# A change to a kernel

A Trainium2 kernel in Tile for eight cores. Each change is traced through the code before it is run; then its result is given, and at the end why.

## The inputs

From the reference program:

~~~python
kernel_name = 'mk_conv_preact_d1_conv_nchw256_f8da57'
_drawn_inputs = setup_float32
def setup_float32(seed: int = 0):
    np.random.seed(seed)
    _w = jnp.asarray
    def _rec_inputs():
        import jax
        import jax.numpy as jnp
        _gk = jax.random.key(0)
        x = 7.22e-05 + 1 * jax.random.normal(jax.random.fold_in(_gk, 1), (8, 256, 64, 64), jnp.float32)
        return x
    x = _rec_inputs()
    def _L0_conv_setup():
        import jax, jax.numpy as jnp
        import numpy as np
        H = 8
        DK = 64
        L = 64
        BN_EPS = 1e-05
        def calc_reindexing_tensor(l, Lr):
            x = jnp.arange(l)[:, None, None]
            i = jnp.arange(l)[None, :, None]
            r = jnp.arange(-(Lr - 1), Lr)[None, None, :]
            return ((i - x == r) & (jnp.abs(i - x) <= Lr)).astype(jnp.float32)
        key = jax.random.key(0)
        ks = jax.random.split(key, 6)
        b, c, x, y = (8, 256, 64, 64)
        dim_hidden = H * DK
        return {'img': jax.random.normal(ks[0], (b, c, x, y), jnp.float32), 'w_qkv': jax.random.normal(ks[1], (dim_hidden * 3, c), jnp.float32) * 0.02, 'w_out': jax.random.normal(ks[2], (c, dim_hidden), jnp.float32) * 0.02, 'b_out': jnp.zeros((c,), jnp.float32), 'rel_rows': jax.random.normal(ks[3], (2 * L - 1, DK), jnp.float32), 'rel_columns': jax.random.normal(ks[4], (2 * L - 1, DK), jnp.float32), 'bn_gamma': jnp.ones((DK,), jnp.float32), 'bn_beta': jnp.zeros((DK,), jnp.float32)}
    _L0_conv_all = _L0_conv_setup()
    _L0_conv_in = {k: v for k, v in _L0_conv_all.items() if k in ('w_qkv', 'w_out', 'b_out', 'rel_rows', 'rel_columns', 'bn_gamma', 'bn_beta', )}
    del _L0_conv_all
    return {
        "x": x,
        "L0_conv_w_qkv": _L0_conv_in["w_qkv"],
        "L0_conv_w_out": _L0_conv_in["w_out"],
        "L0_conv_b_out": _L0_conv_in["b_out"],
        "L0_conv_rel_rows": _L0_conv_in["rel_rows"],
        "L0_conv_rel_columns": _L0_conv_in["rel_columns"],
        "L0_conv_bn_gamma": _L0_conv_in["bn_gamma"],
        "L0_conv_bn_beta": _L0_conv_in["bn_beta"],
    }
def setup_float32(seed=0):
    import zlib
    import numpy as np
    out = dict(_drawn_inputs(seed))
    spreads = {'L0_conv_b_out': (0.0, 0.8), 'L0_conv_bn_gamma': (1.0, 0.2), 'L0_conv_bn_beta': (0.0, 0.1)}
    factors = {}
    for name, (base, spread) in spreads.items():
        noise = np.random.default_rng([zlib.crc32(name.encode()), seed]).standard_normal(out[name].shape)
        drawn = base * np.exp(spread * noise) if base else spread * noise
        out[name] = jnp.asarray(drawn.astype(out[name].dtype))
    for name, factor in factors.items():
        out[name] = (out[name] * factor).astype(out[name].dtype)
    return out
def setup_inputs():
    return {k: jnp.asarray(v).astype(jnp.bfloat16) for k, v in setup_float32(0).items()}
~~~

## The kernel

This version passes the check below.

~~~python
from contextlib import ExitStack
import numpy as np
import concourse.bass as bass
from concourse import mybir
from concourse.libnrt import PhysicalAddress, logical_to_physical_core_id, get_dma_mask_from_physical
BF = mybir.dt.bfloat16
F32 = mybir.dt.float32
ACT = mybir.ActivationFunctionType
ALU = mybir.AluOpType
AX = mybir.AxisListType
ALL = [list(range(8))]
XC = 8
CH = [(0, 4), (4, 4)] + [(x0, 8) for x0 in range(8, 64, 8)]
def input_shard_spec():
    return {"x": (("core_a", "core_b", "hbm"), None, None, None)}
class Balance:
    def __init__(self, nc):
        self.nc = nc
        self.act = 0.0
        self.dve = 0.0
    def pick(self, cols, n=1):
        ca, cd = n * (0.833 * cols + 55), n * (1.042 * cols + 68)
        if self.act + ca <= self.dve + cd:
            self.act += ca
            return self.nc.scalar.copy
        self.dve += cd
        return self.nc.vector.tensor_copy
    def level(self):
        self.act = self.dve = 0.0
def root_of(arm):
    r = arm.logical % 8
    base = arm.logical - r
    root = PhysicalAddress.from_phys(logical_to_physical_core_id(base, arm.node_id_4), node_id=arm.node_id_4)
    mask = get_dma_mask_from_physical(arm.pa.phys, root.phys)
    tot = 0
    for rr in range(1, 8):
        sp = logical_to_physical_core_id(base + rr, arm.node_id_4)
        tot += bin(get_dma_mask_from_physical(sp, root.phys)).count("1")
    return r, root, mask, tot
def kernel(tc, ins, outs):
    nc = tc.nc
    E = mybir.EngineType
    x, out = ins["x"], outs[0]
    xv = x.rearrange("b (t p) h w -> p (b t) (h w)", p=128)
    ov = out.rearrange("b (t p) h w -> p b t (h w)", p=128)
    wqkv, wout = ins["L0_conv_w_qkv"], ins["L0_conv_w_out"]
    const_np = np.concatenate([
        np.eye(128, dtype=np.float32),
        np.kron(np.eye(16, dtype=np.float32), np.full((8, 8), 1.0 / 8, np.float32)),
        np.concatenate([np.eye(64, dtype=np.float32)] * 2, axis=0)], axis=1)
    const_d = nc.inline_tensor(const_np, name="const_c")
    with ExitStack() as es:
        P = es.enter_context(tc.sbuf_pool(name="persist", bufs=1))
        K3 = es.enter_context(tc.sbuf_pool(name="work", bufs=3))
        PS = es.enter_context(tc.tile_pool(name="ps", bufs=3, space=bass.MemoryType.PSUM))
        PA = es.enter_context(tc.tile_pool(name="pa", bufs=1, space=bass.MemoryType.PSUM))
        DR = es.enter_context(tc.tile_pool(name="dr", bufs=1, space=bass.MemoryType.DRAM))
        es.enter_context(tc.manual_schedule(engines={E.PE, E.Activation, E.DVE}))
        bal = Balance(nc)
        V, A, T, G = nc.vector, nc.scalar, nc.tensor, nc.gpsimd
        def ps2(dt=F32):
            if dt == F32:
                return PS.tile([128, 2, 512], F32, name="ps", tag="ps")
            return PS.tile([128, 2, 1024], dt, name="psb", tag="ps")
        wk_ = K3.tile([128, 4, 256], BF, name="wk_", tag="ek", bufs=2)
        wv_ = K3.tile([128, 4, 256], BF, name="wv_", tag="ek", bufs=2)
        wn = P.tile([128, 4, 256], BF, name="wn")
        const = P.tile([128, 320], F32, name="const")
        identf, grp, fold = const[:, 0:128], const[:, 128:256], const[:, 256:320]
        xs = P.tile([128, 2, 4096], BF, name="xs", tag="X")
        for lo, hi in ((0, 1024), (1024, 2048), (2048, 3072), (3072, 3584), (3584, 4096)):
            nc.sync.dma_start(out=xs[:, :, lo:hi], in_=xv[:, :, lo:hi])
        nc.sync.dma_start(out=const[:], in_=const_d[:])
        for i_, t_ in enumerate((wn, wk_, wv_)):
            nc.sync.dma_start(out=t_[:], in_=wqkv[i_ * 512:(i_ + 1) * 512, :].rearrange("(n p) c -> p n c", p=128))
        relr = P.tile([128, 2, 64], BF, name="relr")
        relc = P.tile([128, 2, 64], BF, name="relc")
        for d in range(2):
            G.dma_start(out=relr[:127, d], in_=ins["L0_conv_rel_rows"][:, :])
            G.dma_start(out=relc[:127, d], in_=ins["L0_conv_rel_columns"][:, :])
        bo = P.tile([128, 2], BF, name="bo")
        G.dma_start(out=bo[:], in_=ins["L0_conv_b_out"].rearrange("(t p) -> p t", p=128))
        won = P.tile([128, 2, 512], BF, name="won")
        G.dma_start(out=won[:], in_=wout.rearrange("(n p) c -> p n c", p=128))
        gb = P.tile([64, 2], BF, name="gb")
        G.dma_start(out=gb[:, 0:1], in_=ins["L0_conv_bn_gamma"].rearrange("(d o) -> d o", o=1))
        G.dma_start(out=gb[:, 1:2], in_=ins["L0_conv_bn_beta"].rearrange("(d o) -> d o", o=1))
        ones = P.tile([128, 128], F32, name="ones")
        V.memset(ones[:], 1.0)
        nh = P.tile([128, 2], F32, name="nh")
        V.memset(nh[:], -0.5)
        ph = P.tile([128, 2], F32, name="ph")
        V.memset(ph[:], 0.5)
        onesb = P.tile([128, 128], BF, name="onesb")
        V.memset(onesb[:], 1.0)
        rest = P.tile([128, 512], BF, name="rest", tag="g1")
        V.memset(rest[:], 0.0)
        warm = P.tile([1, 1], F32, name="warm")
        A.activation(out=warm[:], in_=ones[0:1, 0:1], func=ACT.Exp)
        ident = P.tile([128, 128], BF, name="ident")
        pw = PA.tile([128, 2, 512], F32, name="pw", tag="acc")
        for k in range(24):
            T.matmul(pw[:, k % 2], lhsT=onesb[:], rhs=rest[:], start=True, stop=True)
        xh = P.tile([128, 2, 4096], BF, name="xh")
        bst = P.tile([128, 2, 8, 6], F32, name="bst")
        sa = P.tile([128, 2, 3], F32, name="sa")
        def dstat(t, n, k):
            V.bn_stats(out=bst[:, t, n], in_=xs[:, t, k * 512:(k + 1) * 512])
        def astat(n, lo, hi):
            A.activation(out=xh[:, 1, lo:hi], in_=xs[:, 1, lo:hi], func=ACT.Identity, scale=1.0 / 4096, accum_out=sa[:, 0, n:n + 1])
            A.activation(out=xh[:, 1, lo:hi], in_=xs[:, 1, lo:hi], func=ACT.Square, scale=1.0 / 64, accum_out=sa[:, 1, n:n + 1])
        for k in (0, 1):
            dstat(0, k, k)
        for k in (0, 1):
            dstat(1, k, k)
        for k in (2, 3, 4, 5):
            dstat(0, k, k)
        astat(0, 1024, 2048)
        astat(1, 2048, 3072)
        astat(2, 3584, 4096)
        A.copy(out=ident[:], in_=identf)
        dstat(1, 2, 6)
        for k in (6, 7):
            dstat(0, k, k)
        wqT = P.tile([128, 2, 4, 2, 64], BF, name="wqT")
        ptq = ps2(BF)
        for kt in range(2):
            for n in range(4):
                T.transpose(out=ptq[:, kt, n * 128:(n + 1) * 128], in_=wn[:, n, kt * 128:(kt + 1) * 128], identity=ident[:])
        for kt in range(2):
            A.copy(out=wqT[:, kt].rearrange("p t u d -> p u t d"),
                   in_=ptq[:, kt, 0:512].rearrange("p (u t d) -> p u t d", u=2, t=4))
        mv = P.tile([128, 2, 2], F32, name="mv")
        V.bn_aggr(out=mv[:, 1], in_=bst[:, 1, 0:3].rearrange("p c s -> p (c s)"))
        V.bn_aggr(out=mv[:, 0], in_=bst[:, 0].rearrange("p c s -> p (c s)"))
        for t in (1, 0):
            V.scalar_tensor_tensor(out=mv[:, t, 1:2], in0=mv[:, t, 0:1], scalar=mv[:, t, 0:1], in1=mv[:, t, 1:2],
                                   op0=ALU.mult, op1=ALU.add)
        V.tensor_scalar(out=mv[:, 1], in0=mv[:, 1], scalar1=3.0 / 8, scalar2=None, op0=ALU.mult)
        pg = ps2()
        for n in range(3):
            T.matmul(pg[:, 0, 2:4], lhsT=grp, rhs=sa[:, :, n], start=(n == 0), stop=False)
        T.matmul(pg[:, 0, 2:4], lhsT=grp, rhs=mv[:, 1], start=False, stop=True)
        T.matmul(pg[:, 0, 0:2], lhsT=grp, rhs=mv[:, 0], start=True, stop=True)
        gm = P.tile([128, 2, 2], F32, name="gm")
        V.tensor_copy(out=gm[:].rearrange("p a b -> p (a b)"), in_=pg[:, 0, 0:4])
        gvar = P.tile([128, 2], F32, name="gvar")
        V.tensor_mul(out=gvar[:], in0=gm[:, :, 0], in1=gm[:, :, 0])
        V.tensor_sub(out=gvar[:], in0=gm[:, :, 1], in1=gvar[:])
        V.tensor_scalar(out=gvar[:], in0=gvar[:], scalar1=0.0, scalar2=1e-5, op0=ALU.max, op1=ALU.add)
        grs = P.tile([128, 2], F32, name="grs")
        G.tensor_tensor(out=grs[:], in0=gvar[:], in1=nh[:], op=ALU.pow)
        nmr = P.tile([128, 2], F32, name="nmr")
        V.scalar_tensor_tensor(out=nmr[:], in0=gm[:, :, 0], scalar=-1.0, in1=grs[:], op0=ALU.mult, op1=ALU.mult)
        def norm(eng, t, lo, hi):
            if eng is A:
                A.activation(out=xh[:, t, lo:hi], in_=xs[:, t, lo:hi], func=ACT.Identity, bias=nmr[:, t:t + 1], scale=grs[:, t:t + 1])
            else:
                V.tensor_scalar(out=xh[:, t, lo:hi], in0=xs[:, t, lo:hi], scalar1=grs[:, t:t + 1], scalar2=nmr[:, t:t + 1],
                                op0=ALU.mult, op1=ALU.add)
        norm(V, 0, 0, 512)
        norm(V, 1, 0, 512)
        norm(A, 1, 512, 1024)
        norm(V, 0, 512, 1024)
        norm(V, 0, 1024, 2048)
        norm(V, 1, 1024, 2048)
        norm(V, 0, 2048, 3072)
        norm(A, 1, 2048, 3072)
        norm(V, 0, 3072, 4096)
        norm(V, 1, 3072, 4096)
        gstd = P.tile([128, 2], F32, name="gstd")
        G.tensor_tensor(out=gstd[:], in0=gvar[:], in1=ph[:], op=ALU.pow)
        dstd = P.tile([128, 2, 256], F32, name="dstd")
        G.memset(dstd[:], 0.0)
        for t in range(2):
            G.tensor_scalar(out=dstd[:, t, t * 128:(t + 1) * 128], in0=identf, scalar1=gstd[:, t:t + 1], scalar2=None, op0=ALU.mult)
        bsum = P.tile([128, 2], F32, name="bsum")
        V.tensor_add(out=bsum[:], in0=bo[:], in1=gm[:, :, 0])
        xhy = P.tile([128, 2, 64, 64], BF, name="xhy", tag="X")
        wkvT = P.tile([128, 2, 1024], BF, name="wkvT")
        woT = P.tile([128, 4, 256], BF, name="woT")
        rT = P.tile([128, 128], BF, name="rT")
        cT_ = P.tile([128, 128], BF, name="cT_")
        q = P.tile([128, 4, 4096], BF, name="q", tag="q")
        def rel_T():
            pt = ps2(BF)
            T.transpose(out=pt[:, 0, 0:127], in_=relr[:127].rearrange("p a d -> p (a d)"), identity=ident[:127, :127])
            T.transpose(out=pt[:, 0, 128:255], in_=relc[:127].rearrange("p a d -> p (a d)"), identity=ident[:127, :127])
            V.tensor_copy(out=rT[:, 0:127], in_=pt[:, 0, 0:127])
            V.tensor_copy(out=cT_[:, 0:127], in_=pt[:, 0, 128:255])
        def wkv_T(kt):
            pt = PA.tile([128, 2, 1024], BF, name="ptw", tag="acc") if kt else ps2(BF)
            for n in range(8):
                T.transpose(out=pt[:, 0, n * 128:(n + 1) * 128],
                            in_=(wk_, wv_)[n // 4][:, n % 4, kt * 128:(kt + 1) * 128], identity=ident[:])
            A.copy(out=wkvT[:, kt], in_=pt[:, 0])
        def wo_T():
            pt = ps2(BF)
            for k in range(4):
                for o in range(2):
                    T.transpose(out=pt[:, 0, k * 256 + o * 128:k * 256 + (o + 1) * 128],
                                in_=won[:, o, k * 128:(k + 1) * 128], identity=ident[:])
            bal.pick(1024)(out=woT[:].rearrange("p k o -> p (k o)"), in_=pt[:, 0, :])
        def perm(c, t, eng):
            eng(out=xhy[:, t, c * 8:(c + 1) * 8], in_=xh[:, t].rearrange("p (i y) -> p y i", i=64)[:, c * 8:(c + 1) * 8])
        wkv_T(0)
        wkv_T(1)
        for c in range(2, 8):
            perm(c, 1, G.tensor_copy)
        for mc in range(8):
            for tp in range(2):
                pq = ps2()
                for t2 in range(2):
                    t = tp * 2 + t2
                    for kt in range(2):
                        T.matmul(pq[:, t2], lhsT=wqT[:, kt, t].rearrange("p u d -> p (u d)"),
                                 rhs=xh[:, kt, mc * 512:(mc + 1) * 512], start=(kt == 0), stop=(kt == 1))
                bal.pick(1024)(out=q[:, 2 * tp:2 * tp + 2, mc * 512:(mc + 1) * 512], in_=pq[:])
            if mc == 3:
                rel_T()
            if mc == 4:
                wo_T()
            perm(mc, 0, V.tensor_copy)
            if mc < 2:
                perm(mc, 1, A.copy)
        v = P.tile([128, 32, 4, 130], BF, name="v", tag="v")
        G.memset(v[:, :, :, 128:129], 1.0)
        Sx = P.tile([128, 32, 4, 2, 64], BF, name="Sx", tag="A")
        qv = q[:].rearrange("p t (x yp y2) -> p x y2 t yp", x=64, y2=2)
        bal.level()
        def vpart(jp):
            pv = PA.tile([128, 2, 512], F32, name="pv", tag="acc") if jp % 2 else ps2()
            for j2 in range(2):
                j = 2 * jp + j2
                for kt in range(2):
                    T.matmul(pv[:, j2], lhsT=xhy[:, kt, 2 * j:2 * j + 2].rearrange("p y i -> p (y i)"),
                             rhs=wkvT[:, kt, 512:1024], start=(kt == 0), stop=(kt == 1))
            bal.pick(1024)(out=v[:, 2 * jp:2 * jp + 2, :, 0:128], in_=pv[:].rearrange("p j (a e) -> p j a e", a=4))
        def sx(xq):
            pss = ps2()
            for x4 in range(4):
                xx = xq * 4 + x4
                for u in range(2):
                    for y2 in range(2):
                        T.matmul(pss[y2 * 64:(y2 + 1) * 64, u, x4 * 128:(x4 + 1) * 128],
                                 lhsT=rT[u * 64:(u + 1) * 64, 63 - xx:127 - xx],
                                 rhs=qv[u * 64:(u + 1) * 64, xx, y2], start=True, stop=True)
            ev = bal.pick(512, 2)
            for u in range(2):
                ev(out=Sx[:, :, :, u, xq * 4:(xq + 1) * 4].rearrange("p yp t x -> p t yp x"),
                   in_=pss[:, u].rearrange("p (x t yp) -> p t yp x", x=4, t=4))
        for jp in range(8):
            vpart(2 * jp)
            vpart(2 * jp + 1)
            sx(2 * jp)
            sx(2 * jp + 1)
        Yh = P.tile([128, 64, 258], BF, name="Yh", tag="B")
        G.memset(Yh[:, :, 0:1], 1.0)
        G.memset(Yh[:, :, 257:258], 1.0)
        spill = DR.tile([2, 64, 64, 256], BF, name="spill")
        gram = PA.tile([128, 2, 512], F32, name="gram", tag="acc")
        vv = v[:].rearrange("p j (u a) c -> p j u (a c)", u=2)
        bal.level()
        def yh(yp):
            py = ps2()
            for t in range(4):
                voff = (t // 2) * 130 + (t % 2) * 64
                for y2 in range(2):
                    h = slice(y2 * 64, (y2 + 1) * 64)
                    T.matmul(py[:, y2, t * 128:(t + 1) * 128], lhsT=Sx[h, yp, t].rearrange("p u x -> p (u x)"),
                             rhs=vv[h, yp, :, voff:voff + 64], start=True, stop=True)
            ev = bal.pick(512, 2)
            for u in range(2):
                h = slice(u * 64, (u + 1) * 64)
                ev(out=Yh[h, 2 * yp:2 * yp + 2, 1:257].rearrange("p y (t e) -> p y t e", t=4),
                   in_=py[h].rearrange("p y (t u e) -> p y t u e", t=4, u=2)[:, :, :, u, :])
            if yp % 4 == 3:
                for u in range(2):
                    y0 = 2 * (yp - 3)
                    nc.sync.dma_start(out=spill[u, y0:y0 + 8].rearrange("y x f -> x y f"),
                                      in_=Yh[u * 64:(u + 1) * 64, y0:y0 + 8, 1:257])
        def gr(yp):
            for y2 in range(2):
                y = 2 * yp + y2
                for a in range(2):
                    for u in range(2):
                        h = slice(u * 64, (u + 1) * 64)
                        T.matmul(gram[:, u, a * 129:(a + 1) * 129], lhsT=Yh[h, y, 1 + a * 128:129 + a * 128],
                                 rhs=Yh[h, y, a * 129:(a + 1) * 129],
                                 start=(y == 0 and a == 0), stop=(y == 63), skip_group_check=True)
        for yp in range(32 + 3):
            if yp < 32:
                yh(yp)
            if yp >= 3:
                gr(yp - 3)
        YT = P.tile([128, 64, 256], BF, name="YT", tag="A")
        for g in range(8):
            for u in range(2):
                nc.sync.dma_start(out=YT[u * 64:(u + 1) * 64, g * 8:(g + 1) * 8], in_=spill[u, :, g * 8:(g + 1) * 8])
        st = P.tile([128, 2, 2, 2], F32, name="st")
        junk = P.tile([128, 2, 128], F32, name="junk", tag="Uj")
        for a in range(2):
            g0 = 129 * a + (1 - a)
            V.tensor_copy(out=st[:, a, :, 0:1], in_=gram[:, :, 257 * a:257 * a + 1])
            V.tensor_tensor(out=junk[:], in0=gram[:, :, g0:g0 + 128], in1=const[:, 0:128].unsqueeze(1).to_broadcast([128, 2, 128]), op=ALU.mult)
            V.tensor_reduce(out=st[:, a, :, 1], in_=junk[:], axis=AX.X, op=ALU.add)
        xk = {}
        def kexp(jp, dg=None):
            pk = ps2()
            ek = K3.tile([128, 2, 512], BF, name="ek", tag="ek", bufs=2)
            for j2 in range(2):
                j = 2 * jp + j2
                for kt in range(2):
                    T.matmul(pk[:, j2], lhsT=xhy[:, kt, 2 * j:2 * j + 2].rearrange("p y i -> p (y i)"),
                             rhs=wkvT[:, kt, 0:512], start=(kt == 0), stop=(kt == 1 and dg is None))
                for i_ in range(0 if dg is None else 2):
                    T.matmul(pk[:, j2], lhsT=onesb[:], rhs=dg[:, i_].rearrange("p a d -> p (a d)"), start=False, stop=(i_ == 1))
            A.activation(out=ek[:], in_=pk[:], func=ACT.Exp)
            bal.act += 950
            xk[jp] = ek
        def cacc(jp):
            ek = xk.pop(jp)
            for j2 in range(2):
                j = 2 * jp + j2
                for p in range(4):
                    T.matmul(ctx[:, p // 2, (p % 2) * 256:(p % 2) * 256 + 129], lhsT=ek[:, j2, p * 128:(p + 1) * 128],
                             rhs=v[:, j, p, 0:129], start=(j == 0 and p % 2 == 0), stop=(j == 31),
                             skip_group_check=True)
        qx = q[:].rearrange("p t (x y) -> p y t x", x=64)
        def sy(half, yq):
            xsl = slice(half * 32, half * 32 + 32)
            pz = ps2()
            for b in range(2):
                for y4 in range(4):
                    y = yq * 8 + b * 4 + y4
                    for u in range(2):
                        h = slice(u * 64, (u + 1) * 64)
                        T.matmul(pz[h, b, y4 * 128:(y4 + 1) * 128], lhsT=cT_[h, 63 - y:127 - y],
                                 rhs=qx[h, y, :, xsl], start=True, stop=True)
            ev = bal.pick(512, 2)
            for b in range(2):
                y = yq * 8 + b * 4
                ev(out=Sy[:, :, xsl, y:y + 4], in_=pz[:, b].rearrange("p (y t x) -> p t x y", y=4, t=4))
        every = P.tile([64, 8, 2], F32, name="every")
        scol = P.tile([64, 2], F32, name="scol")
        def bn_send():
            pc = ps2()
            for a in range(2):
                for u in range(2):
                    T.matmul(pc[0:64, 0, 0:2], lhsT=fold, rhs=st[:, a, u], start=(a + u == 0), stop=(a + u == 2))
            V.tensor_copy(out=scol[:], in_=pc[0:64, 0, 0:2])
            with tc.collective(replica_groups=ALL, shared_outs=[every[:]], sems=1) as cc:
                cc.remote_dma_broadcast_einops(every[:], scol[:], remote_sem=cc.sems[0], repeat="R p f -> S p R f")
                cc.wait_inc(cc.sems[0], 16, acquire=[every[:]])
        acb = P.tile([128, 2, 4, 64], BF, name="acb")
        dac = P.tile([64, 2, 64], F32, name="dac")
        def bn_cols():
            me = P.tile([64, 2], F32, name="me")
            V.tensor_reduce(out=me[:], in_=every[:].rearrange("p r f -> p f r"), axis=AX.X, op=ALU.add)
            V.tensor_scalar(out=me[:], in0=me[:], scalar1=1.0 / (64 * 64 * 64), scalar2=None, op0=ALU.mult)
            bvar = P.tile([64, 1], F32, name="bvar")
            V.tensor_mul(out=bvar[:], in0=me[:, 0:1], in1=me[:, 0:1])
            V.tensor_sub(out=bvar[:], in0=me[:, 1:2], in1=bvar[:])
            V.tensor_scalar(out=bvar[:], in0=bvar[:], scalar1=0.0, scalar2=1e-5, op0=ALU.max, op1=ALU.add)
            brs = P.tile([64, 1], F32, name="brs")
            G.tensor_tensor(out=brs[:], in0=bvar[:], in1=nh[0:64, 0:1], op=ALU.pow)
            ac = P.tile([64, 2], F32, name="ac")
            V.tensor_mul(out=ac[:, 0:1], in0=brs[:], in1=gb[:, 0:1])
            V.tensor_mul(out=ac[:, 1:2], in0=me[:, 0:1], in1=ac[:, 0:1])
            V.tensor_sub(out=ac[:, 1:2], in0=gb[:, 1:2], in1=ac[:, 1:2])
            for i_ in range(2):
                V.tensor_scalar(out=dac[:, i_], in0=const[0:64, 0:64], scalar1=ac[:, i_:i_ + 1], scalar2=None, op0=ALU.mult)
        def bn_rows():
            pb = ps2()
            T.matmul(pb[:, 0, 0:128], lhsT=ones[0:64, :], rhs=dac[:].rearrange("p a e -> p (a e)"), start=True, stop=True)
            V.tensor_copy(out=acb[:], in_=pb[:, 0, 0:128].rearrange("p (a o e) -> p a o e", a=2, o=1).to_broadcast([128, 2, 4, 64]))
        ab = acb[:].rearrange("p a t e -> p a (t e)")
        def affine(k):
            xsl = slice(k * XC, (k + 1) * XC)
            V.tensor_tensor(out=YT[:, xsl], in0=YT[:, xsl], in1=ab[:, 0:1].to_broadcast([128, XC, 256]), op=ALU.mult)
            V.tensor_tensor(out=YT[:, xsl], in0=YT[:, xsl], in1=ab[:, 1:2].to_broadcast([128, XC, 256]), op=ALU.add)
            bal.dve += 2270
        rs = P.tile([128, 2, 2, 1], F32, name="rs")
        cbf = P.tile([128, 4, 128], BF, name="cbf")
        G.memset(cbf[:], 0.0)
        cT = P.tile([128, 4, 128], BF, name="cT", tag="g1")
        Mt = P.tile([128, 2, 256], BF, name="Mt")
        def m_norm():
            cv = ctx[:].rearrange("p a (b c) -> p a b c", b=2)
            V.reciprocal(out=rs[:], in_=cv[:, :, :, 128:129])
            for h2 in range(2):
                h = slice(h2 * 64, (h2 + 1) * 64)
                V.tensor_tensor(out=cbf[h].rearrange("p (a b) e -> p a b e", a=2)[:, :, :, h2 * 64:(h2 + 1) * 64],
                                in0=cv[h, :, :, h2 * 64:(h2 + 1) * 64],
                                in1=rs[h].to_broadcast([64, 2, 2, 64]), op=ALU.mult)
        def m_tr():
            pt = ps2(BF)
            for p in range(4):
                T.transpose(out=pt[:, 0, p * 128:(p + 1) * 128], in_=cbf[:, p], identity=ident[:])
            A.copy(out=cT[:].rearrange("p a b -> p (a b)"), in_=pt[:, 0, 0:512])
        def m_u():
            U = P.tile([128, 4, 256], BF, name="U", tag="Uj")
            pu = ps2()
            for p in range(4):
                T.matmul(pu[:, p // 2, (p % 2) * 256:(p % 2 + 1) * 256], lhsT=cT[:, p], rhs=woT[:, p], start=True, stop=True)
            A.copy(out=U[:].rearrange("p (a b) o -> p a (b o)", a=2), in_=pu[:])
            return U
        def m_m(U):
            pm = ps2()
            for kt in range(2):
                for p in range(4):
                    T.matmul(pm[:, kt, 0:256], lhsT=wn[:, p, kt * 128:(kt + 1) * 128], rhs=U[:, p], start=(p == 0), stop=(p == 3))
            V.tensor_tensor(out=Mt[:], in0=pm[:, :, 0:256], in1=dstd[:], op=ALU.add)
        rels = {}
        def rel_tile(k, xp, ev=None):
            x0, n = CH[k]
            if k not in rels:
                rels[k] = K3.tile([128, 4, 8, 64], BF, name="rel", bufs=2)
            rel = rels[k]
            pr = ps2()
            for x2 in range(2):
                xx = x0 + xp * 2 + x2
                for tp in range(2):
                    for u in range(2):
                        h = slice(u * 64, (u + 1) * 64)
                        T.matmul(pr[:, u, tp * 256 + x2 * 128: tp * 256 + (x2 + 1) * 128],
                                 lhsT=YT[h, xx, tp * 128:(tp + 1) * 128],
                                 rhs=Sy[h, 2 * tp:2 * tp + 2, xx, :], start=True, stop=True)
            ev = ev or bal.pick(512, 2)
            for t2 in range(2):
                h = slice(t2 * 64, (t2 + 1) * 64)
                ev(out=rel[h, :, xp * 2:xp * 2 + 2, :],
                   in_=pr[h].rearrange("p u (tp x t y) -> p (u tp) x t y", tp=2, x=2, t=2)[:, :, :, t2, :])
        good = P.tile([128, 2, 2, 2], F32, name="good")
        cnt = P.tile([1, 1], mybir.dt.int32, name="cnt")
        cntf = P.tile([1, 1], F32, name="cntf")
        def g_test():
            sums = ctx[:].rearrange("p a (b c) -> p a b c", b=2)[:, :, :, 128:129]
            V.tensor_scalar(out=good[:, 0].unsqueeze(3), in0=sums, scalar1=1e-20, scalar2=None, op0=ALU.is_ge)
            V.scalar_tensor_tensor(out=good[:, 1].unsqueeze(3), in0=sums, scalar=1e25, in1=good[:, 0].unsqueeze(3), op0=ALU.is_le, op1=ALU.mult)
        def g_count():
            pc = ps2()
            T.matmul(pc[0:1, 0, 0:4], lhsT=ones[:, 0:1], rhs=good[:, 1].rearrange("p a b -> p (a b)"), start=True, stop=True)
            V.tensor_reduce(out=cntf[:], in_=pc[0:1, 0, 0:4], axis=AX.X, op=ALU.add)
            V.tensor_copy(out=cnt[:], in_=cntf[:])
        def ctx_safe():
            mx = P.tile([128, 4, 8], F32, name="mx")
            for p in range(4):
                for m2 in range(4):
                    pk = ps2()
                    for b in range(2):
                        m0 = (2 * m2 + b) * 512
                        for kt in range(2):
                            T.matmul(pk[:, b], lhsT=wkvT[:, kt, p * 128:(p + 1) * 128], rhs=xh[:, kt, m0:m0 + 512],
                                     start=(kt == 0), stop=(kt == 1))
                    V.tensor_reduce(out=mx[:, p, 2 * m2:2 * m2 + 2], in_=pk[:], axis=AX.X, op=ALU.max)
            mrow = P.tile([128, 4], F32, name="mrow")
            V.tensor_reduce(out=mrow[:], in_=mx[:], axis=AX.X, op=ALU.max)
            hib = P.tile([128, 4], BF, name="hib")
            V.tensor_scalar(out=hib[:], in0=mrow[:], scalar1=-1.0, scalar2=None, op0=ALU.mult)
            hl = P.tile([128, 2, 4], F32, name="hl")
            V.tensor_copy(out=hl[:, 0], in_=hib[:])
            V.scalar_tensor_tensor(out=hl[:, 1], in0=mrow[:], scalar=-1.0, in1=hl[:, 0], op0=ALU.mult, op1=ALU.subtract)
            dg = P.tile([128, 2, 4, 128], BF, name="dg", tag="Uj")
            for i_ in range(2):
                for p in range(4):
                    V.tensor_scalar(out=dg[:, i_, p], in0=ident[:], scalar1=hl[:, i_, p:p + 1], scalar2=None, op0=ALU.mult)
            for jp in range(16):
                kexp(jp, dg)
                cacc(jp)
        bal.level()
        kexp(0)
        bn_send()
        ctx = PA.tile([128, 2, 512], F32, name="ctx", tag="acc")
        Sy = P.tile([128, 4, 64, 64], BF, name="Sy", tag="B")
        na = 0
        for jp in range(1, 16):
            kexp(jp)
            cacc(jp - 1)
            if jp == 4:
                bn_cols()
                bn_rows()
            if jp >= 5 and na < 8:
                affine(na)
                na += 1
            if jp % 3 == 2 and jp >= 5:
                sy(0, (jp - 5) // 3 * 2)
                sy(0, (jp - 5) // 3 * 2 + 1)
        cacc(15)
        m_norm()
        g_test()
        bal.level()
        rel_tile(0, 0, V.tensor_copy)
        m_tr()
        g_count()
        rel_tile(0, 1, V.tensor_copy)
        U = m_u()
        rel_tile(1, 0, V.tensor_copy)
        n_good = nc.values_load(cnt[:], engines=[E.PE, E.Activation, E.DVE], min_val=0, max_val=512)
        m_m(U)
        with tc.If(n_good < 512):
            ctx_safe()
            m_norm()
            m_tr()
            m_m(m_u())
        bal.level()
        todo = []
        def fill(n):
            for _ in range(min(n, len(todo))):
                todo.pop(0)()
        def out_part(gc, sem, slot, k, entry):
            x0, n = CH[k]
            w = n * 64
            c0 = x0 * 64
            rel = rels.pop(k)
            po = PA.tile([128, 2, 512], F32, name="po", tag="acc")
            per = -(-len(todo) // 2)
            for o in range(2):
                for kt in range(2):
                    T.matmul(po[:, o, 0:w], lhsT=Mt[:, kt, o * 128:(o + 1) * 128],
                             rhs=xh[:, kt, c0:c0 + w], start=(kt == 0), stop=False)
                for kk in range(4):
                    T.matmul(po[:, o, 0:w], lhsT=woT[:, kk, o * 128:(o + 1) * 128],
                             rhs=rel[:, kk, 0:n].rearrange("p x y -> p (x y)"), start=False, stop=(kk == 3))
                if o == 0:
                    fill(per)
            ob = K3.tile([128, 2, 512], BF, name="ob")
            obv = ob[:].rearrange("p t w -> p (t w)")[:, 0:2 * w].rearrange("p (t w) -> p t w", t=2)
            for o in range(2):
                A.activation(out=obv[:, o], in_=po[:, o, 0:w], func=ACT.Identity, bias=bsum[:, o:o + 1], scale=1.0)
            bal.act += 2 * (0.833 * w + 145)
            fill(len(todo))
            for arm in tc.SwitchCoreId([E.Pool, E.SP], n=128):
                r, root, mask, tot_ = root_of(arm)
                if r == 0:
                    if entry:
                        gc.wait_entry_barrier(synchronizes=entry)
                    nc.sync.dma_start(out=ov[:, 0, :, c0:c0 + w], in_=obv)
                    gc.wait_inc(sem, tot_, acquire=[slot])
                    nc.sync.dma_start(out=ov[:, 1:8, :, c0:c0 + w], in_=slot.rearrange("p s (t w) -> p s t w", t=2))
                else:
                    gc.remote_dma(slot[:, r - 1], obv.rearrange("p t w -> p (t w)"), remote_sem=sem,
                                  pid=root.pnc, routing_id=root.rid, dma_engine_mask=mask)
        def land(name, tag, n, w=512):
            t = P.tile([128, n, 7, 2 * w], BF, name=name, tag=tag)
            return t, [t[:, i] for i in range(n)]
        rounds = [[("landX", "X", 2, 256), ("landV", "v", 2, 512)], [("landQ", "q", 2, 512)],
                  [("landX", "X", 1, 512), ("landV", "v", 2, 512)]]
        left = [(k, xp) for k in range(1, len(CH)) for xp in range(CH[k][1] // 2)][1:]
        sy_left = [(1, yq) for yq in range(8)]
        k = 0
        for ri, rnd in enumerate(rounds):
            tiles, places = [], []
            for args in rnd:
                t, pl = land(*args)
                tiles.append(t[:])
                places += pl
            with tc.collective(replica_groups=ALL, shared_outs=tiles, sems=len(places), stream=ri) as gc:
                for n, slot in enumerate(places):
                    while left and left[0][0] == k + 1:
                        todo.append(lambda a=left.pop(0): rel_tile(*a))
                    for _ in range(2 if k < 4 else 0):
                        todo.append(lambda a=sy_left.pop(0): sy(*a))
                    out_part(gc, gc.sems[n], slot, k, None if n else tiles)
                    k += 1
~~~

## The check

Each version is built for the chip and then run in the instruction-level simulator with its race detector on. The run must end, and the outputs must be finite and agree with the reference within bounds. A version can fail by a data race, a semaphore race, a deadlock, NaN or inf, wrong values, a read of memory that it has not written, or a refusal by the build. The simulator fills memory that was never written with NaN and refuses most reads of bytes that still belong to an earlier tile. Tile gives a tile its slot at its first write; tiles of one tag take their slots in the order in which the code first writes them, while other ready work may be reordered; a deadlock over slots is found when the kernel is built.

## Change 1, to the kernel above

~~~diff
--- before.py
+++ after.py
@@ -10,7 +10,7 @@
 AX = mybir.AxisListType
 ALL = [list(range(8))]
 XC = 8
-CH = [(0, 4), (4, 4)] + [(x0, 8) for x0 in range(8, 64, 8)]
+CH = [(x0, 4) for x0 in range(0, 64, 4)]
 def input_shard_spec():
     return {"x": (("core_a", "core_b", "hbm"), None, None, None)}
 class Balance:
@@ -55,7 +55,7 @@
         PS = es.enter_context(tc.tile_pool(name="ps", bufs=3, space=bass.MemoryType.PSUM))
         PA = es.enter_context(tc.tile_pool(name="pa", bufs=1, space=bass.MemoryType.PSUM))
         DR = es.enter_context(tc.tile_pool(name="dr", bufs=1, space=bass.MemoryType.DRAM))
-        es.enter_context(tc.manual_schedule(engines={E.PE, E.Activation, E.DVE}))
+        es.enter_context(tc.manual_schedule(engines={E.PE, E.Activation, E.DVE, E.Pool}))
         bal = Balance(nc)
         V, A, T, G = nc.vector, nc.scalar, nc.tensor, nc.gpsimd
         def ps2(dt=F32):
@@ -99,7 +99,7 @@
         A.activation(out=warm[:], in_=ones[0:1, 0:1], func=ACT.Exp)
         ident = P.tile([128, 128], BF, name="ident")
         pw = PA.tile([128, 2, 512], F32, name="pw", tag="acc")
-        for k in range(24):
+        for k in range(34):
             T.matmul(pw[:, k % 2], lhsT=onesb[:], rhs=rest[:], start=True, stop=True)
         xh = P.tile([128, 2, 4096], BF, name="xh")
         bst = P.tile([128, 2, 8, 6], F32, name="bst")
@@ -122,14 +122,6 @@
         dstat(1, 2, 6)
         for k in (6, 7):
             dstat(0, k, k)
-        wqT = P.tile([128, 2, 4, 2, 64], BF, name="wqT")
-        ptq = ps2(BF)
-        for kt in range(2):
-            for n in range(4):
-                T.transpose(out=ptq[:, kt, n * 128:(n + 1) * 128], in_=wn[:, n, kt * 128:(kt + 1) * 128], identity=ident[:])
-        for kt in range(2):
-            A.copy(out=wqT[:, kt].rearrange("p t u d -> p u t d"),
-                   in_=ptq[:, kt, 0:512].rearrange("p (u t d) -> p u t d", u=2, t=4))
         mv = P.tile([128, 2, 2], F32, name="mv")
         V.bn_aggr(out=mv[:, 1], in_=bst[:, 1, 0:3].rearrange("p c s -> p (c s)"))
         V.bn_aggr(out=mv[:, 0], in_=bst[:, 0].rearrange("p c s -> p (c s)"))
@@ -142,6 +134,14 @@
             T.matmul(pg[:, 0, 2:4], lhsT=grp, rhs=sa[:, :, n], start=(n == 0), stop=False)
         T.matmul(pg[:, 0, 2:4], lhsT=grp, rhs=mv[:, 1], start=False, stop=True)
         T.matmul(pg[:, 0, 0:2], lhsT=grp, rhs=mv[:, 0], start=True, stop=True)
+        wqT = P.tile([128, 2, 4, 2, 64], BF, name="wqT")
+        ptq = ps2(BF)
+        for kt in range(2):
+            for n in range(4):
+                T.transpose(out=ptq[:, kt, n * 128:(n + 1) * 128], in_=wn[:, n, kt * 128:(kt + 1) * 128], identity=ident[:])
+        for kt in range(2):
+            A.copy(out=wqT[:, kt].rearrange("p t u d -> p u t d"),
+                   in_=ptq[:, kt, 0:512].rearrange("p (u t d) -> p u t d", u=2, t=4))
         gm = P.tile([128, 2, 2], F32, name="gm")
         V.tensor_copy(out=gm[:].rearrange("p a b -> p (a b)"), in_=pg[:, 0, 0:4])
         gvar = P.tile([128, 2], F32, name="gvar")
@@ -156,24 +156,18 @@
             if eng is A:
                 A.activation(out=xh[:, t, lo:hi], in_=xs[:, t, lo:hi], func=ACT.Identity, bias=nmr[:, t:t + 1], scale=grs[:, t:t + 1])
             else:
-                V.tensor_scalar(out=xh[:, t, lo:hi], in0=xs[:, t, lo:hi], scalar1=grs[:, t:t + 1], scalar2=nmr[:, t:t + 1],
-                                op0=ALU.mult, op1=ALU.add)
-        norm(V, 0, 0, 512)
-        norm(V, 1, 0, 512)
-        norm(A, 1, 512, 1024)
-        norm(V, 0, 512, 1024)
-        norm(V, 0, 1024, 2048)
-        norm(V, 1, 1024, 2048)
+                eng.tensor_scalar(out=xh[:, t, lo:hi], in0=xs[:, t, lo:hi], scalar1=grs[:, t:t + 1], scalar2=nmr[:, t:t + 1],
+                                  op0=ALU.mult, op1=ALU.add)
+        for t in range(2):
+            norm(V, t, 0, 512)
+        for t in range(2):
+            norm(V, t, 512, 1024)
+        for t in range(2):
+            norm(V, t, 1024, 2048)
         norm(V, 0, 2048, 3072)
         norm(A, 1, 2048, 3072)
-        norm(V, 0, 3072, 4096)
-        norm(V, 1, 3072, 4096)
-        gstd = P.tile([128, 2], F32, name="gstd")
-        G.tensor_tensor(out=gstd[:], in0=gvar[:], in1=ph[:], op=ALU.pow)
-        dstd = P.tile([128, 2, 256], F32, name="dstd")
-        G.memset(dstd[:], 0.0)
         for t in range(2):
-            G.tensor_scalar(out=dstd[:, t, t * 128:(t + 1) * 128], in0=identf, scalar1=gstd[:, t:t + 1], scalar2=None, op0=ALU.mult)
+            norm(G, t, 3072, 4096)
         bsum = P.tile([128, 2], F32, name="bsum")
         V.tensor_add(out=bsum[:], in0=bo[:], in1=gm[:, :, 0])
         xhy = P.tile([128, 2, 64, 64], BF, name="xhy", tag="X")
@@ -207,6 +201,12 @@
         wkv_T(1)
         for c in range(2, 8):
             perm(c, 1, G.tensor_copy)
+        gstd = P.tile([128, 2], F32, name="gstd")
+        G.tensor_tensor(out=gstd[:], in0=gvar[:], in1=ph[:], op=ALU.pow)
+        dstd = P.tile([128, 2, 256], F32, name="dstd")
+        G.memset(dstd[:], 0.0)
+        for t in range(2):
+            G.tensor_scalar(out=dstd[:, t, t * 128:(t + 1) * 128], in0=identf, scalar1=gstd[:, t:t + 1], scalar2=None, op0=ALU.mult)
         for mc in range(8):
             for tp in range(2):
                 pq = ps2()
@@ -327,7 +327,7 @@
                              rhs=v[:, j, p, 0:129], start=(j == 0 and p % 2 == 0), stop=(j == 31),
                              skip_group_check=True)
         qx = q[:].rearrange("p t (x y) -> p y t x", x=64)
-        def sy(half, yq):
+        def sy(half, yq, ev=None):
             xsl = slice(half * 32, half * 32 + 32)
             pz = ps2()
             for b in range(2):
@@ -337,7 +337,7 @@
                         h = slice(u * 64, (u + 1) * 64)
                         T.matmul(pz[h, b, y4 * 128:(y4 + 1) * 128], lhsT=cT_[h, 63 - y:127 - y],
                                  rhs=qx[h, y, :, xsl], start=True, stop=True)
-            ev = bal.pick(512, 2)
+            ev = ev or bal.pick(512, 2)
             for b in range(2):
                 y = yq * 8 + b * 4
                 ev(out=Sy[:, :, xsl, y:y + 4], in_=pz[:, b].rearrange("p (y t x) -> p t x y", y=4, t=4))
@@ -394,19 +394,19 @@
                                 in0=cv[h, :, :, h2 * 64:(h2 + 1) * 64],
                                 in1=rs[h].to_broadcast([64, 2, 2, 64]), op=ALU.mult)
         def m_tr():
-            pt = ps2(BF)
+            pt = PA.tile([128, 2, 1024], BF, name="ptm", tag="acc")
             for p in range(4):
                 T.transpose(out=pt[:, 0, p * 128:(p + 1) * 128], in_=cbf[:, p], identity=ident[:])
-            A.copy(out=cT[:].rearrange("p a b -> p (a b)"), in_=pt[:, 0, 0:512])
+            V.tensor_copy(out=cT[:].rearrange("p a b -> p (a b)"), in_=pt[:, 0, 0:512])
         def m_u():
             U = P.tile([128, 4, 256], BF, name="U", tag="Uj")
-            pu = ps2()
+            pu = PA.tile([128, 2, 512], F32, name="pu", tag="acc")
             for p in range(4):
                 T.matmul(pu[:, p // 2, (p % 2) * 256:(p % 2 + 1) * 256], lhsT=cT[:, p], rhs=woT[:, p], start=True, stop=True)
-            A.copy(out=U[:].rearrange("p (a b) o -> p a (b o)", a=2), in_=pu[:])
+            V.tensor_copy(out=U[:].rearrange("p (a b) o -> p a (b o)", a=2), in_=pu[:])
             return U
         def m_m(U):
-            pm = ps2()
+            pm = PA.tile([128, 2, 512], F32, name="pm", tag="acc")
             for kt in range(2):
                 for p in range(4):
                     T.matmul(pm[:, kt, 0:256], lhsT=wn[:, p, kt * 128:(kt + 1) * 128], rhs=U[:, p], start=(p == 0), stop=(p == 3))
@@ -465,6 +465,8 @@
             for i_ in range(2):
                 for p in range(4):
                     V.tensor_scalar(out=dg[:, i_, p], in0=ident[:], scalar1=hl[:, i_, p:p + 1], scalar2=None, op0=ALU.mult)
+            nonlocal ctx
+            ctx = PA.tile([128, 2, 512], F32, name="ctx2", tag="acc")
             for jp in range(16):
                 kexp(jp, dg)
                 cacc(jp)
@@ -477,7 +479,7 @@
         for jp in range(1, 16):
             kexp(jp)
             cacc(jp - 1)
-            if jp == 4:
+            if jp == 3:
                 bn_cols()
                 bn_rows()
             if jp >= 5 and na < 8:
@@ -486,18 +488,19 @@
             if jp % 3 == 2 and jp >= 5:
                 sy(0, (jp - 5) // 3 * 2)
                 sy(0, (jp - 5) // 3 * 2 + 1)
+        rel_tile(0, 0, A.copy)
         cacc(15)
         m_norm()
         g_test()
         bal.level()
-        rel_tile(0, 0, V.tensor_copy)
+        rel_tile(0, 1, A.copy)
         m_tr()
         g_count()
-        rel_tile(0, 1, V.tensor_copy)
-        U = m_u()
-        rel_tile(1, 0, V.tensor_copy)
+        sy(1, 0, A.copy)
+        m_u_ = m_u()
+        sy(1, 1, A.copy)
         n_good = nc.values_load(cnt[:], engines=[E.PE, E.Activation, E.DVE], min_val=0, max_val=512)
-        m_m(U)
+        m_m(m_u_)
         with tc.If(n_good < 512):
             ctx_safe()
             m_norm()
@@ -514,7 +517,6 @@
             c0 = x0 * 64
             rel = rels.pop(k)
             po = PA.tile([128, 2, 512], F32, name="po", tag="acc")
-            per = -(-len(todo) // 2)
             for o in range(2):
                 for kt in range(2):
                     T.matmul(po[:, o, 0:w], lhsT=Mt[:, kt, o * 128:(o + 1) * 128],
@@ -522,10 +524,8 @@
                 for kk in range(4):
                     T.matmul(po[:, o, 0:w], lhsT=woT[:, kk, o * 128:(o + 1) * 128],
                              rhs=rel[:, kk, 0:n].rearrange("p x y -> p (x y)"), start=False, stop=(kk == 3))
-                if o == 0:
-                    fill(per)
-            ob = K3.tile([128, 2, 512], BF, name="ob")
-            obv = ob[:].rearrange("p t w -> p (t w)")[:, 0:2 * w].rearrange("p (t w) -> p t w", t=2)
+            ob = K3.tile([128, 2, w], BF, name="ob", bufs=4)
+            obv = ob[:]
             for o in range(2):
                 A.activation(out=obv[:, o], in_=po[:, o, 0:w], func=ACT.Identity, bias=bsum[:, o:o + 1], scale=1.0)
             bal.act += 2 * (0.833 * w + 145)
@@ -541,13 +541,12 @@
                 else:
                     gc.remote_dma(slot[:, r - 1], obv.rearrange("p t w -> p (t w)"), remote_sem=sem,
                                   pid=root.pnc, routing_id=root.rid, dma_engine_mask=mask)
-        def land(name, tag, n, w=512):
+        def land(name, tag, n, w=256):
             t = P.tile([128, n, 7, 2 * w], BF, name=name, tag=tag)
             return t, [t[:, i] for i in range(n)]
-        rounds = [[("landX", "X", 2, 256), ("landV", "v", 2, 512)], [("landQ", "q", 2, 512)],
-                  [("landX", "X", 1, 512), ("landV", "v", 2, 512)]]
-        left = [(k, xp) for k in range(1, len(CH)) for xp in range(CH[k][1] // 2)][1:]
-        sy_left = [(1, yq) for yq in range(8)]
+        rounds = [[("landX", "X", 2), ("landV", "v", 4)], [("landQ", "q", 4)], [("landX", "X", 2), ("landV", "v", 4)]]
+        left = [(k, xp) for k in range(1, len(CH)) for xp in range(CH[k][1] // 2)]
+        sy_left = [(1, yq) for yq in range(2, 8)]
         k = 0
         for ri, rnd in enumerate(rounds):
             tiles, places = [], []
@@ -559,7 +558,7 @@
                 for n, slot in enumerate(places):
                     while left and left[0][0] == k + 1:
                         todo.append(lambda a=left.pop(0): rel_tile(*a))
-                    for _ in range(2 if k < 4 else 0):
+                    for _ in range(1 if k < 6 else 0):
                         todo.append(lambda a=sy_left.pop(0): sy(*a))
                     out_part(gc, gc.sems[n], slot, k, None if n else tiles)
                     k += 1
~~~

### Trace

1. The diff, in order.
- `CH` becomes 16 chunks of 4 rows; this touches `rel`, `po`, `ob`, the landing slots and the sems.
- `manual_schedule` now includes `E.Pool`.
- There are 34 warm-up matmuls instead of 24 (`pw`, tag `acc`).
- The `wqT`/`ptq` block moves behind the `pg` matmuls (tag `ps`).
- `norm` uses `eng`; columns 3072:4096 go to G, and 1:512:1024 goes from A to V.
- `gstd`/`dstd` move behind the G perms.
- `sy` gains `ev`.
- `m_tr`, `m_u` and `m_m` take PSUM from `acc` and are evacuated on V.
- `ctx_safe` rebinds `ctx` to `ctx2`.
- `bn_cols`/`bn_rows` run at jp 3.
- `rel_tile(0, 0)` precedes `cacc(15)`; `sy(1, 0)` and `sy(1, 1)` precede the If.
- `out_part` drops the mid fill; `ob` is [128,2,w] with 4 bufs.
- `land`, `rounds`, `left` and `sy_left` are resized.

2. Chunks against slots. `CH` has 64/4 = 16 entries. Places are 2+4, 4, 2+4 = 16, so k runs 0..15. `w = n * 64` is 256, so `ob` is [128,2,256] and the flattened `obv` has 512 columns. `slot[:, r - 1]` comes from `[128, n, 7, 2 * w]`, so it also has 512. `slot.rearrange("p s (t w) -> p s t w", t=2)` gives [128,7,2,256], equal to `ov[:, 1:8, :, c0:c0 + w]`. The last chunk has c0 = 3840 and ends at 4096. Shapes agree.

3. Tag sizes. landX: 2*7*512*2 = 14336 bytes against xs at 16384. landV: 4*7*512*2 = 28672 against v at 32*4*130*2 = 33280. landQ: 28672 against q at 32768. `ob` goes from 3*2048 to 4*1024 bytes. Nothing grows.

4. Does a landing tile replace data still read? landX and landV replace `xhy` and `v`, whose last readers are `kexp`/`cacc`, in `ctx_safe` at the latest, coded before round 0. landQ replaces `q`, read by `sy`. `sy_left` holds yq 2..7, one each for k = 0..5, and `fill(len(todo))` runs it inside that `out_part`. Round 0 has six places, k 0..5, so the last `sy` is issued before round 1 opens at k = 6. The third round follows the SP DMAs that read the first round's slots, and Tile tracks those reads.

5. `rel` tiles. `left` covers k 1..15 with xp 0,1; chunk 0 has both xp's made by `rel_tile(0, 0, A.copy)` and `rel_tile(0, 1, A.copy)`. At k = 0 the todo holds (1,0), (1,1), `sy(1,2)`; at k = 7 it holds (8,0), (8,1); at k = 15 `left` is empty. `rels.pop(k)` finds k every time. With two buffers, k+1 is written after the matmuls on k are issued, and k+2 waits for k's readers, which come earlier on PE. Each tile writes x 0..3 and the matmul reads `rel[:, kk, 0:n]` with n = 4, so the unwritten half is never read.

6. Is `Sy` written before `rel_tile` reads it? Rows x < 32 need `sy(0, 0..7)`: jp 5, 8, 11, 14 issue pairs (0,1), (2,3), (4,5), (6,7). `rel_tile(0, 0)` comes after the loop. Its `YT` rows 0 and 1 were made affine at jp 5. Rows from 32 belong to k = 8, made at k = 7; `sy(1, *)` ended at k = 5. `affine` runs jp 5..12, eight blocks of 8 rows. Closed.

7. The `acc` slot, bufs=1. First-write order is ctx, ptm, pu, pm, [ctx2, ptm, pu, pm], po. ptm needs the ctx readers `m_norm` and `g_test`, both on V and coded earlier. pu needs V's cT copy; PE runs transposes, the `g_count` matmul, `sy(1, 0)`, then the pu matmuls, while V runs cT copy, the count, U copy. `sy(1, 0)` is evacuated by A, which waits for neither. pm needs the U copy, and V's add follows it. No cycle appears. ptm is 2*1024*2 = 4 KiB, two banks; PSUM stays 3*2 + 2 = 8 banks.

8. Would the fallback read a lost `ctx`? The old tile's bytes have gone to ptm. `nonlocal ctx` names a variable that `kernel` assigns, and `ctx_safe` does not use the name before that line, so Python accepts it. `ctx = PA.tile(..., name="ctx2", tag="acc")` is bound before `cacc(jp)`, and `cacc` and `m_norm` read the same closure cell. The `mx` pass uses only `ps2()`. ctx2's first matmul in each bank has `start` (j == 0 and p % 2 == 0); the other p finds its bits clear and overwrites, as the Trainium skill describes for two groups in one bank with disjoint columns. `g_test` is not repeated. Tag `Uj` runs junk, U, dg, U, with each reader issued before the next writer.

9. Coverage by `norm`. t=0: V 0:512, 512:1024, 1024:2048, 2048:3072; G 3072:4096. t=1: the same with A at 2048:3072. Complete. G's `tensor_scalar` works on SBUF bf16 with two [128,1] pointers, `grs` and `nmr`, both F32. G already ran the op with one pointer; the Trainium skill forbids GpSimd PSUM, and none is touched. The `astat` scratch in `xh[:, 1]` is an earlier write on A, a WAW that Tile orders.

10. Pool-to-Pool hazards. The Trainium skill warns that one Q7 core may run ahead of another, so a Pool read of another core's partitions needs a wait. `grs` to norm, norm to perm, and memset to the `dstd` tensor_scalar all stay in their own partition, hence on one core; Tile's dependencies exist besides.

11. Can Pool's code order block? Its list is loads, `grs`, two norms, six perms, `gstd`/`dstd`, v ones, Yh ones, cbf, then `brs` and the collectives' blocks (which instructions a collective puts on Pool is not printed). `grs` waits V's `gvar`; V's `nmr` waits `grs`; the G norms wait `nmr`. The first `xhy` write is G's perm, which waits for all norms on `xs`; those on V and A are coded before it and need only `nmr` and `grs`. The perms read all of `xh[:, 1]`, written by then. The Yh and v memsets are first writes of their tags. `brs` follows the send in `bn_send` in code too. Every Pool wait points at earlier code.

12. The moved `wqT`. PE does pg, then ptq. pg needs sa (A) and mv (V), neither behind ptq; ptq needs `ident`, copied before. A does the wqT copy, then `norm(A, 1, 2048, 3072)`. `pg` is released by the `gm` copy. Its 2:4 group stops before the 0:2 `start`, so clearing bits loses nothing.

13. BN at jp 3. `bn_cols` needs `every`, filled after every core has run `bn_send`, which follows `kexp(0)` on each. No core sends later than its own wait. `acb` is written before `affine(0)` at jp 5.

14. Semaphores. Each place has its own `gc.sems[n]`; `sems=len(places)` gives 6, 4, 6. `tot_` is independent of size. Only place 0 of a round calls `wait_entry_barrier`, in the root's arm. The `sems=` arguments add up to seventeen with bn's one; the Trainium skill gives 256 per core, and the builder's own share is not printed.

15. `ob` with four buffers: root frees one when the `ov[:, 0]` DMA ends, peers when their remote DMA has read it. Neither depends on a later `ob`.

16. Weighing. No step left a fault. The riskiest new access is the fallback's accumulation after `ctx` gave up its slot, closed by the rebinding to `ctx2` before `cacc`; next is landQ over `q`, closed by `1 if k < 6`. What remains is the unprinted handling of Pool under manual schedule with collectives, and of more sems. The forecast is a pass.

Verdict before the run: it passes the check (chance of passing: 84 in 100).

### Result

The version passed the check.

## Why change 1 passed

A near version deadlocked:

~~~text
concourse.bass_interp.DeadlockException: Deadlock detected!
Tile landX_2468 (needed by I-2471, InstRemoteDMABroadcastHostgenTriggerAnt from kernel.py::555) is waiting for a slot of tag 'X' of pool 'persist' (bufs=1); all of that tag's slots are held by xhy_252.
Tile landV_2469 (needed by I-2471, InstRemoteDMABroadcastHostgenTriggerAnt from kernel.py::555) is waiting for a slot of tag 'v' of pool 'persist' (bufs=1); all of that tag's slots are held by v_411.
Tile ptm_1947 (needed by I-1948, InstMatmult from kernel.py::399) is waiting for a slot of tag 'acc' of pool 'pa' (bufs=1); all of that tag's slots are held by ctx_1498.
[cut]
~~~

From that version to this one:

~~~diff
--- before.py
+++ after.py
@@ -466,4 +466,6 @@
                 for p in range(4):
                     V.tensor_scalar(out=dg[:, i_, p], in0=ident[:], scalar1=hl[:, i_, p:p + 1], scalar2=None, op0=ALU.mult)
+            nonlocal ctx
+            ctx = PA.tile([128, 2, 512], F32, name="ctx2", tag="acc")
             for jp in range(16):
                 kexp(jp, dg)
~~~

The easiest place to break is the single slot of tag `acc`. The change moves `m_tr` from `ps2(BF)` to `PA.tile(..., name="ptm", tag="acc")`, and `PA` has `bufs=1`, so `ptm` needs the slot that `ctx` holds.

Stage 0.5 of Tile's pipeline makes a tile's release depend on all its accessors. In the near version `ctx_safe` still calls `cacc(jp)` on the old `ctx`, and the following `m_norm()` reads it. Those accesses stand in the code after the first `m_tr()`. So `ptm` waits for `ctx` to be released, while `ctx` waits for accessors that come after `ptm`. The message names that pair: `ptm_1947` waits, and the slot is "held by ctx_1498". The waits of `landX_2468` on `xhy_252` and `landV_2469` on `v_411` are likely consequences, because `kexp` and `cacc` in the fallback read `xhy` and `v`.

Here `nonlocal ctx` and `ctx = PA.tile(..., name="ctx2", tag="acc")` give the fallback its own tile. The last accessors of the first `ctx` are then `m_norm()` and `g_test()`, both ahead of `m_tr()`. `ctx2` takes the slot after `pm`, and the fallback's `ptm` comes after `ctx2`'s readers.

In the kernel before the change, `m_tr`, `m_u` and `m_m` used `ps2`, so one `ctx` could live through the fallback.

On a chip. No chip run of this version is shown, and a pass in the simulator leaves that open.

The trace in hindsight. The forecast was right. Steps 7 and 8 decided it: step 7 names `m_norm` and `g_test` as the readers `ptm` must wait for, and step 8 finds the rebinding. Step 8 asks about "a lost `ctx`"; the near version's message shows a slot cycle at that place.

Step 11 is false in "The perms read all of `xh[:, 1]`": the six Pool perms, c = 2 to 7, read 6 * 8 = 48 of the 64 columns of each row. The verdict does not rest on it.

The pass settles for the checker the doubts of steps 11, 14 and 16: Pool under `manual_schedule` with collectives, and `sems=` arguments that add up to seventeen. Whether the test's inputs enter `tc.If(n_good < 512)` is not printed, so the fallback's values may be not run.

To carry over. When tiles move onto a `bufs=1` tag, list every accessor of the tile already holding that slot, those inside a conditional fallback included; if one comes after the new tile's first write and cannot be reordered before it, as under `manual_schedule` here, give the fallback its own tile or leave the new tiles on another tag, as with `ps2` before the change.
